# A change to a kernel

A Trainium2 kernel in raw Bass. Each change is traced through the code before it is run; then its result is given, and at the end why.

## The inputs

From the reference program:

~~~python
kernel_name = 'mk_dlrm_tower_d1_rec_r8_0f5ca0'
~~~

The reference program's inputs, by name, type and shape:

~~~text
r_dense_features: float32 [512, 128]
ids: int32 [512, 26]
tbl_0: float32 [125000, 128]
tbl_1: float32 [12500, 128]
tbl_2: float32 [1000, 128]
tbl_3: float32 [1250, 128]
tbl_4: float32 [12500, 128]
tbl_5: float32 [1000, 128]
tbl_6: float32 [1000, 128]
tbl_7: float32 [12500, 128]
tbl_8: float32 [1250, 128]
tbl_9: float32 [1000, 128]
tbl_10: float32 [1250, 128]
tbl_11: float32 [1000, 128]
tbl_12: float32 [1000, 128]
tbl_13: float32 [1000, 128]
tbl_14: float32 [1250, 128]
tbl_15: float32 [12500, 128]
tbl_16: float32 [12500, 128]
tbl_17: float32 [1000, 128]
tbl_18: float32 [1250, 128]
tbl_19: float32 [1250, 128]
tbl_20: float32 [12500, 128]
tbl_21: float32 [12500, 128]
tbl_22: float32 [1000, 128]
tbl_23: float32 [1000, 128]
tbl_24: float32 [12500, 128]
tbl_25: float32 [1000, 128]
W_top1: float32 [607, 512]
b_top1: float32 [512]
W_top2: float32 [512, 256]
b_top2: float32 [256]
W_top3: float32 [256, 1]
~~~

## The kernel

This version passes the check below.

~~~python
from contextlib import ExitStack
import concourse.bass as bass
from concourse import mybir
from concourse.alu_op_type import AluOpType as ALU
P = 128
B = 512
ROWS = [125000, 12500, 1000, 1250, 12500, 1000, 1000, 12500, 1250, 1000, 1250, 1000, 1000, 1000,
        1250, 12500, 12500, 1000, 1250, 1250, 12500, 12500, 1000, 1000, 12500, 1000]
F = len(ROWS)
D = 128
H1, H2 = 512, 256
BT = B // P
SP = 125
SEL = [f for f in range(F) if ROWS[f] == 1000] + [f for f in range(F) if ROWS[f] == 1250][:1]
GAT = [f for f in range(F) if f not in SEL]
NS, NG = len(SEL), len(GAT)
SKS = [ROWS[f] // SP for f in SEL]
SK, SKM = min(SKS), max(SKS)
SPLIT = SP // 16 * 16
AK = 1
VKS = [sk - AK for sk in SKS]
SK_AT = [sum(SKS[:n]) for n in range(NS + 1)]
VK_AT = [sum(VKS[:n]) for n in range(NS + 1)]
DVE_OF = [(n, k) for n in range(NS) for k in range(VKS[n])]
ROW_AT = {SK: 0, SKM: SK}
OH = 8
IB = 7
NI = 5
PICKS = 5
OA = 2
PB = 3
TB = 3
VP = 32
NV = F + 1
COLS = 28
DENSE_AT, SEL_AT, GAT_AT = 0, 1, 1 + NS
VECTOR_OF = [0] + [1 + f for f in SEL] + [1 + f for f in GAT]
TWICE = VP - NV
QV = 4
GROUPS = [(t, a, min(NG, a + QV)) for t in range(BT) for a in range(0, NG, QV)]
GROUPS_OF = [[n for n, group in enumerate(GROUPS) if group[0] == t] for t in range(BT)]
GP = P // 4
NEAR, RUN, FAR = 19, 13, 8
FAR_FIRST = (NEAR * VP - 2, NEAR * VP + NEAR + 1)
PAIRS = NEAR * RUN + 2 * FAR * FAR
KC = 3
CR = PAIRS // KC
KH = H1 // P
MH = H2 // P
BANK = 512
TR, GRAM = 0, 6
Z_BANK, H1_BANKS, H2_BANK = 2, (3, 4), 5
LAST = BT - 1
WARM, PAD = 4, 8
SEL_GROUPS = ((0, 3), (3, 6), (6, 9), (9, 11), (11, 12))
SEL_BANKS = ((2, 3, 4), (5, 6, 7))
GROUP_AT = [j for j, (a, b) in enumerate(SEL_GROUPS) for _ in range(a, b)]
IDS_AT = (5, 6, 7, 0, 1)
def dlrm_tower(nc, x, ids, ids_sel, ids_wide, tables, w_pairs, w_dense, w2, small, y):
    fp32 = mybir.dt.float32
    fp32r = mybir.dt.float32r
    u32 = mybir.dt.uint32
    i32 = mybir.dt.int32
    ACT = mybir.ActivationFunctionType
    with ExitStack() as ctx:
        def sb(name, shape, dt=fp32):
            return ctx.enter_context(nc.sbuf_tensor(name, shape, dt))
        def sem(name):
            return ctx.enter_context(nc.semaphore(name))
        ids_sb = sb("ids_sb", [P, BT, F], u32)
        ids_raw = sb("ids_raw", [NS, B], i32)
        ids_f = sb("ids_f", [P, B], fp32r)
        ids_h = sb("ids_h", [NS, B], mybir.dt.float16)
        pick = sb("pick", [P, NI, SP], fp32r)
        ids_all = sb("ids_all", [P, IB, B], mybir.dt.float16)
        x_sb = sb("x_sb", [P, B])
        emb = sb("emb", [P, BT, NG, D])
        row_int = sb("row_int", [P, SK + SKM], i32)
        row_no = sb("row_no", [P, SK + SKM])
        row_neg = sb("row_neg", [P, SK + SKM])
        part = sb("part", [P, PB, SKM * D])
        table_hi = sb("table_hi", [P, TB, SKM, D], fp32r)
        table_lo = sb("table_lo", [P, TB, SKM, D], fp32r)
        onehot = sb("onehot", [P, OH, B], fp32r)
        onehot_a = sb("onehot_a", [P, OA, B], fp32r)
        vecs = sb("vecs", [P, B, VP])
        gram = sb("gram", [P, 2, COLS * VP])
        picked = sb("picked", [P, PAIRS])
        pairs = sb("pairs", [P, 2, KC, P])
        wp = sb("wp", [P, KC, H1])
        wd = sb("wd", [P, H1])
        w2_sb = sb("w2_sb", [P, KH, H2])
        small_sb = sb("small_sb", [P, KH + 2 * MH])
        h1 = sb("h1", [P, 2, KH, P])
        h2 = sb("h2", [P, 2, MH, P])
        ident = sb("ident", [P, P])
        zeros = sb("zeros", [P, B], mybir.dt.bfloat16)
        ps = ctx.enter_context(nc.psum_tensor("ps", [P, 8 * BANK], fp32))
        def bank(b, n=1):
            return ps[:, b * BANK:(b + n) * BANK]
        def sel_bank(n):
            return SEL_BANKS[GROUP_AT[n] % 2][n - SEL_GROUPS[GROUP_AT[n]][0]]
        y_sb = ids_raw[0:1, :].bitcast(fp32)
        wd_two = part[:, NS % PB, 0:2 * H1].rearrange("p (a n) -> p a n", a=2)
        b1_sb = small_sb[:, 0:KH]
        b2_sb = small_sb[:, KH:KH + MH]
        w3_sb = small_sb[:, KH + MH:KH + 2 * MH]
        ids_in = sem("ids_in")
        ids_sel_in = sem("ids_sel_in")
        x_in = sem("x_in")
        first_part_in = [sem(f"first_part_in{i}") for i in range(2)]
        part_in = [sem(f"part_in{i}") for i in range(PB)]
        weights_in = sem("weights_in")
        emb_in = [sem(f"emb_in{n}") for n in range(len(GROUPS))]
        ident_step = sem("ident_step")
        first_pick_ready = sem("first_pick_ready")
        zeros_ready = sem("zeros_ready")
        ids_f_ready = sem("ids_f_ready")
        row_int_ready = sem("row_int_ready")
        row_no_ready = sem("row_no_ready")
        row_neg_ready = sem("row_neg_ready")
        wd_ready = sem("wd_ready")
        ids_spread = sem("ids_spread")
        ids_kept = sem("ids_kept")
        ids_h_ready = sem("ids_h_ready")
        ids_h_out = sem("ids_h_out")
        ids_wide_in = [sem(f"ids_wide_in{n}") for n in range(NI, NS)]
        hi_ready = sem("hi_ready")
        lo_ready = sem("lo_ready")
        onehot_ready = sem("onehot_ready")
        distance_ready = sem("distance_ready")
        onehot_a_ready = sem("onehot_a_ready")
        onehot_used = sem("onehot_used")
        sel_kept = sem("sel_kept")
        dense_kept = sem("dense_kept")
        twice_kept = sem("twice_kept")
        quad_transposed = sem("quad_transposed")
        quad_kept = sem("quad_kept")
        gram_done = sem("gram_done")
        gram_kept = sem("gram_kept")
        picked_ready = sem("picked_ready")
        last_far_ready = sem("last_far_ready")
        pairs_done = sem("pairs_done")
        pairs_kept = sem("pairs_kept")
        h1_done = sem("h1_done")
        h1_kept_act = sem("h1_kept_act")
        h1_kept_dve = sem("h1_kept_dve")
        h2_done = sem("h2_done")
        h2_kept_act = sem("h2_kept_act")
        h2_kept_dve = sem("h2_kept_dve")
        y_done = sem("y_done")
        y_kept = sem("y_kept")
        y_out = sem("y_out")
        def onehot_use(n, k):
            return SK_AT[n] + k + 1
        def parts_landed(n):
            return 32 * (n // PB + (n % PB > 0))
        def splits(n):
            return n + 2
        def lo_splits(n):
            return 2 * (n + 1)
        def h1_place(t, n):
            if t == LAST and n == KH - 1:
                return bank(TR)[:, 0:P]
            return bank(H1_BANKS[n // 2])[:, n % 2 * P:(n % 2 + 1) * P]
        def h2_place(t, m):
            if m == 0:
                return bank(H2_BANK)[:, 0:P]
            return bank(GRAM + 1)[:, 0:P] if t == LAST else bank(H1_BANKS[1])[:, 2 * P:3 * P]
        def last_pairs_place(k):
            return bank(GRAM if k else Z_BANK)[0:CR, k * P:(k + 1) * P]
        def halves(n):
            return slice(0, SKS[n] // 2), slice(SKS[n] // 2, SKS[n])
        def part_rows(n):
            return part[0:SP, n % PB, 0:SKS[n] * D].rearrange("p (k d) -> p k d", k=SKS[n])
        block = ctx.enter_context(nc.Block())
        @block.sync
        def _(sp):
            def load_rows(n, ks, loaded):
                src = tables[SEL[n]].rearrange("(p k) d -> p k d", k=SKS[n])
                for rows in (slice(0, SPLIT), slice(SPLIT, SP)):
                    sp.dma_start(part_rows(n)[rows, ks, :], src[rows, ks, :]).then_inc(loaded, 16)
            def load_table(n):
                if n >= PB:
                    sp.wait_ge(hi_ready, splits(n - PB))
                    sp.wait_ge(lo_ready, lo_splits(n - PB))
                load_rows(n, slice(0, SKS[n]), part_in[n % PB])
            def spread_wide(n):
                if n >= IB:
                    sp.wait_ge(onehot_used, SK_AT[n - IB + 1])
                sp.dma_start(ids_all[:, n % IB, :], ids_wide[n:n + 1, :].broadcast_to([P, B])).then_inc(ids_wide_in[n - NI], 16)
            sp.dma_start(ids_raw[:, :], ids_sel).then_inc(ids_sel_in, 16)
            load_rows(0, halves(0)[0], first_part_in[0])
            load_rows(0, halves(0)[1], first_part_in[1])
            for n in range(1, 5):
                load_table(n)
            sp.dma_start(x_sb[:, :], x).then_inc(x_in, 16)
            sp.wait_ge(ids_h_ready, 1)
            sp.dma_start(ids_wide, ids_h[:, :]).then_inc(ids_h_out, 16)
            sp.wait_ge(ids_h_out, 16)
            for n in range(NI, NS):
                spread_wide(n)
                load_table(n)
            sp.dma_start(wp[:, :, :], w_pairs.rearrange("k p n -> p k n")).then_inc(weights_in, 16)
            sp.wait_ge(hi_ready, splits(NS - PB))
            sp.wait_ge(lo_ready, lo_splits(NS - PB))
            sp.dma_start(wd_two, w_dense.rearrange("a p n -> p a n")).then_inc(weights_in, 16)
            sp.dma_start(w2_sb[:, :, :], w2.rearrange("(k p) n -> p k n", p=P)).then_inc(weights_in, 16)
            sp.dma_start(small_sb[:, :], small).then_inc(weights_in, 16)
            for t in range(BT):
                sp.wait_ge(y_kept, t + 1)
                sp.dma_start(y[t * P:(t + 1) * P, :].rearrange("n a -> a n"),
                             y_sb[:, t * P:(t + 1) * P]).then_inc(y_out, 16)
            sp.wait_ge(y_out, 16 * BT)
        @block.gpsimd
        def _(pool):
            for sk in (SK, SKM):
                pool.iota(row_int[:, ROW_AT[sk]:ROW_AT[sk] + sk], pattern=[[1, sk]], base=0,
                          channel_multiplier=sk).then_inc(row_int_ready, 1)
            pool.memset(ident[:, :], 0.0).then_inc(ident_step, 1)
            pool.wait_ge(ident_step, 1)
            pool.affine_select(out=ident[:, :], in_=ident[:, :], compare_op=ALU.not_equal, fill=1.0,
                               base=0, pattern=[[-1, P]], channel_multiplier=1).then_inc(ident_step, 1)
            pool.wait_ge(ids_in, 16)
            for n, (t, a, b) in enumerate(GROUPS):
                for i in range(a, b):
                    pool.indirect_dma_start(
                        out=emb[:, t, i, :], out_offset=None, in_=tables[GAT[i]],
                        in_offset=bass.IndirectOffsetOnAxis(ap=ids_sb[:, t, GAT[i]:GAT[i] + 1], axis=0),
                    ).then_inc(emb_in[n], 16)
        @block.tensor
        def _(pe):
            def spread_ids(n):
                if n == 0:
                    pe.wait_ge(ids_f_ready, 1)
                    pe.wait_ge(first_pick_ready, 1)
                nc.tensor.matmul(bank(IDS_AT[n])[0:SP, :], pick[0:NS, n, :], ids_f[0:NS, :],
                                 start=True, stop=True).then_inc(ids_spread, 1)
            def select(n):
                j = GROUP_AT[n]
                if n == SEL_GROUPS[1][0]:
                    pe.wait_ge(ids_kept, 3)
                if j >= 2:
                    pe.wait_ge(sel_kept, j - 1)
                for k in range(SKS[n]):
                    if k in (0, SKS[n] // 2):
                        pe.wait_ge(lo_ready, lo_splits(n) - (k == 0))
                    if k < VKS[n]:
                        c = VK_AT[n] + k
                        pe.wait_ge(onehot_ready, c + 1)
                        hot = onehot[0:SP, c % OH, :]
                    else:
                        c = n * AK + k - VKS[n]
                        pe.wait_ge(onehot_a_ready, c + 1)
                        hot = onehot_a[0:SP, c % OA, :]
                    out = bank(sel_bank(n))
                    nc.tensor.matmul(out, table_hi[0:SP, n % TB, k, :], hot, start=(k == 0), stop=False)
                    nc.tensor.matmul(out, table_lo[0:SP, n % TB, k, :], hot,
                                     start=False, stop=(k == SKS[n] - 1)).then_inc(onehot_used, 1)
                    if n == 0 and k in (1, 4):
                        spread_ids(1 if k == 1 else 2)
            def transpose_quad(n):
                t, a, b = GROUPS[n]
                if n == 0:
                    pe.wait_ge(ident_step, 2)
                    pe.wait_ge(ids_kept, 5)
                pe.wait_ge(emb_in[n], 16 * (b - a))
                if n >= 2:
                    pe.wait_ge(quad_kept, n - 1)
                for i in range(b - a):
                    last = nc.tensor.transpose(bank(TR + n % 2)[:, i * P:(i + 1) * P], emb[:, t, a + i, :], ident[:, :])
                last.then_inc(quad_transposed, 1)
            def gram_half(t, half):
                if half == 0:
                    pe.wait_ge(quad_kept, GROUPS_OF[t][-1] + 1)
                    if t == 0:
                        pe.wait_ge(twice_kept, 2)
                        pe.wait_ge(sel_kept, len(SEL_GROUPS))
                    else:
                        pe.wait_ge(gram_kept, 2 * t)
                for g in range(half * GP // 2, (half + 1) * GP // 2):
                    for s in range(4):
                        c = t * P + s * GP + g
                        last = nc.tensor.matmul(
                            ps[s * VP:(s + 1) * VP, GRAM * BANK + g * VP:GRAM * BANK + g * VP + COLS],
                            vecs[:, c, :], vecs[:, c, 0:COLS], start=True, stop=True)
                if half:
                    last.then_inc(gram_done, 1)
            def transpose_pairs(t):
                pe.wait_ge(picked_ready, 3 * (t + 1))
                if t:
                    pe.wait_ge(pairs_kept, t)
                for k in range(KC):
                    last = nc.tensor.transpose(bank(Z_BANK)[0:CR, k * P:(k + 1) * P],
                                               picked[:, k * CR:(k + 1) * CR], ident[:, :])
                last.then_inc(pairs_done, 1)
            def layer1_dense(t):
                if t == 0:
                    pe.wait_ge(sel_kept, 3)
                    pe.wait_ge(x_in, 16)
                    pe.wait_ge(weights_in, 64)
                    pe.wait_ge(wd_ready, 1)
                else:
                    pe.wait_ge(h1_kept_act, KH // 2 * t)
                    pe.wait_ge(h1_kept_dve, KH // 2 * t)
                    pe.wait_ge(h2_kept_dve, t)
                if t == LAST:
                    pe.wait_ge(quad_kept, len(GROUPS) - 1)
                for n in range(KH):
                    nc.tensor.matmul(h1_place(t, n), wd[:, n * P:(n + 1) * P], x_sb[:, t * P:(t + 1) * P],
                                     start=(n % 2 == 0 or t == LAST and n == KH - 1), stop=False)
            def keep_warm(n, rows=P, cols=B, free=Z_BANK):
                for _ in range(n):
                    nc.tensor.matmul(bank(free)[0:rows, 0:cols], zeros[:, 0:rows], zeros[:, 0:cols],
                                     start=True, stop=True)
            def transpose_last_pairs(part):
                t = LAST
                if part == 0:
                    pe.wait_ge(picked_ready, 3 * t + 1)
                    pe.wait_ge(pairs_kept, t)
                else:
                    pe.wait_ge(last_far_ready, 2)
                for k in range(1) if part == 0 else range(1, KC):
                    last = nc.tensor.transpose(last_pairs_place(k), picked[:, k * CR:(k + 1) * CR], ident[:, :])
                last.then_inc(pairs_done, 1)
            def last_layer1_pairs(part):
                t = LAST
                pe.wait_ge(pairs_kept, t + 1 + part)
                for n in range(KH):
                    for k in range(1) if part == 0 else range(1, KC):
                        last = nc.tensor.matmul(h1_place(t, n), wp[0:CR, k, n * P:(n + 1) * P], pairs[0:CR, t % 2, k, :],
                                                start=False, stop=(k == KC - 1 and n > 0))
                    if part and n:
                        last.then_inc(h1_done, 1)
            def layer1_pairs(t, half):
                pe.wait_ge(pairs_kept, t + 1)
                for n in range(half * KH // 2, (half + 1) * KH // 2):
                    for k in range(KC):
                        last = nc.tensor.matmul(h1_place(t, n), wp[0:CR, k, n * P:(n + 1) * P], pairs[0:CR, t % 2, k, :],
                                                start=False, stop=(k == KC - 1 and n % 2 == 1))
                    if n % 2:
                        last.then_inc(h1_done, 1)
            def layer2(t):
                pe.wait_ge(h1_kept_act, KH // 2 * (t + 1))
                pe.wait_ge(h1_kept_dve, KH // 2 * (t + 1))
                if t:
                    pe.wait_ge(y_kept, t)
                for m in range(MH):
                    for k in range(KH):
                        last = nc.tensor.matmul(h2_place(t, m), w2_sb[:, k, m * P:(m + 1) * P], h1[:, t % 2, k, :],
                                                start=(k == 0), stop=(k == KH - 1))
                    last.then_inc(h2_done, 1)
            def last_layer2():
                t = LAST
                pe.wait_ge(y_kept, t)
                pe.wait_ge(h2_kept_dve, t)
                pe.wait_ge(h1_kept_act, KH // 2 * (t + 1))
                for k in range(KH):
                    if k >= KH // 2:
                        pe.wait_ge(h1_kept_dve, KH // 2 * t + k - KH // 2 + 1)
                    for m in range(MH):
                        last = nc.tensor.matmul(h2_place(t, m), w2_sb[:, k, m * P:(m + 1) * P], h1[:, t % 2, k, :],
                                                start=(k == 0), stop=(k == KH - 1))
                        if k == KH - 1:
                            last.then_inc(h2_done, 1)
            def layer3(t):
                pe.wait_ge(h2_kept_act, t + 1)
                for m in range(MH):
                    if m == 1:
                        pe.wait_ge(h2_kept_dve, t + 1)
                    last = nc.tensor.matmul(bank(H2_BANK)[0:1, 2 * P:3 * P], w3_sb[:, m:m + 1], h2[:, t % 2, m, :],
                                            start=(m == 0), stop=(m == MH - 1))
                last.then_inc(y_done, 1)
            pe.wait_ge(zeros_ready, 1)
            keep_warm(PAD, VP, VP, free=GRAM + 1)
            keep_warm(WARM, free=GRAM + 1)
            spread_ids(0)
            keep_warm(5, free=GRAM + 1)
            pe.wait_ge(hi_ready, 1)
            keep_warm(1, free=GRAM + 1)
            select(0)
            spread_ids(3)
            spread_ids(4)
            select(1)
            select(2)
            transpose_quad(0)
            select(3)
            transpose_quad(1)
            select(4)
            transpose_quad(2)
            select(5)
            select(6)
            transpose_quad(3)
            select(7)
            transpose_quad(4)
            select(8)
            select(9)
            transpose_quad(5)
            select(10)
            select(11)
            layer1_dense(0)
            gram_half(0, 0)
            transpose_quad(6)
            transpose_quad(7)
            transpose_quad(8)
            gram_half(0, 1)
            gram_half(1, 0)
            transpose_pairs(0)
            transpose_quad(9)
            layer1_pairs(0, 0)
            layer1_pairs(0, 1)
            gram_half(1, 1)
            layer2(0)
            transpose_quad(10)
            transpose_pairs(1)
            layer3(0)
            layer1_dense(1)
            layer1_pairs(1, 0)
            transpose_quad(11)
            layer1_pairs(1, 1)
            gram_half(2, 0)
            layer2(1)
            gram_half(2, 1)
            transpose_quad(12)
            layer3(1)
            layer1_dense(2)
            transpose_pairs(2)
            transpose_quad(13)
            layer1_pairs(2, 0)
            layer1_pairs(2, 1)
            layer2(2)
            transpose_quad(14)
            layer3(2)
            layer1_dense(3)
            transpose_quad(15)
            gram_half(3, 0)
            gram_half(3, 1)
            keep_warm(4)
            transpose_last_pairs(0)
            transpose_last_pairs(1)
            last_layer1_pairs(0)
            last_layer1_pairs(1)
            last_layer2()
            layer3(3)
        @block.scalar
        def _(act):
            def keep_ids(n):
                act.wait_ge(ids_spread, n + 1)
                act.activation(ids_all[0:SP, n % IB, :], bank(IDS_AT[n])[0:SP, :], ACT.Copy).then_inc(ids_kept, 1)
            def split_hi(n):
                if n >= TB:
                    act.wait_ge(onehot_used, SK_AT[n - TB + 1])
                act.wait_ge(part_in[n % PB], parts_landed(n))
                act.activation(table_hi[0:SP, n % TB, 0:SKS[n], :], part_rows(n), ACT.Copy).then_inc(hi_ready, 1)
            def split_first_hi(half):
                act.wait_ge(first_part_in[half], 32)
                act.activation(table_hi[0:SP, 0, halves(0)[half], :], part_rows(0)[:, halves(0)[half], :],
                               ACT.Copy).then_inc(hi_ready, 1)
            def one_hots(n):
                if n == 0:
                    act.wait_ge(row_neg_ready, 1)
                if n < NI:
                    act.wait_ge(ids_kept, n + 1)
                else:
                    act.wait_ge(ids_wide_in[n - NI], 16)
                for k in range(VKS[n], SKS[n]):
                    c = n * AK + k - VKS[n]
                    if c >= OA:
                        n_used, a = divmod(c - OA, AK)
                        act.wait_ge(onehot_used, onehot_use(n_used, VKS[n_used] + a))
                    hot = onehot_a[0:SP, c % OA, :]
                    act.activation(hot, ids_all[0:SP, n % IB, :], ACT.Abs,
                                   bias=row_neg[0:SP, ROW_AT[SKS[n]] + k:ROW_AT[SKS[n]] + k + 1]).then_inc(distance_ready, 1)
                    act.wait_ge(distance_ready, c + 1)
                    act.activation(hot, hot.bitcast(fp32), ACT.Relu,
                                   bias=1.0, scale=-1.0).then_inc(onehot_a_ready, 1)
            def keep_selected(j):
                a, b = SEL_GROUPS[j]
                act.wait_ge(onehot_used, SK_AT[b])
                src = ps[:, :].rearrange("p (v c) -> p c v", v=8)
                first = sel_bank(a)
                assert [sel_bank(n) for n in range(a, b)] == [first + i for i in range(b - a)]
                act.activation(vecs[:, :, SEL_AT + a:SEL_AT + b], src[:, :, first:first + b - a],
                               ACT.Copy).then_inc(sel_kept, 1)
            def keep_quad(n):
                t, a, b = GROUPS[n]
                act.wait_ge(quad_transposed, n + 1)
                dst = vecs[:, t * P:(t + 1) * P, GAT_AT + a:GAT_AT + b]
                src = bank(TR + n % 2)[:, 0:(b - a) * P].rearrange("p (v c) -> p c v", v=b - a)
                act.activation(dst, src, ACT.Copy).then_inc(quad_kept, 1)
            def pick_near(t):
                act.wait_ge(gram_kept, 2 * t + 1)
                if t:
                    act.wait_ge(pairs_done, t)
                src = gram[:, t % 2, 1:1 + NEAR * (VP + 1)].rearrange("p (w a) -> p w a", w=NEAR)[:, :, 0:RUN]
                act.activation(picked[:, 0:NEAR * RUN].rearrange("p (w a) -> p w a", w=NEAR), src,
                               ACT.Copy).then_inc(picked_ready, 1)
            def pick_far(t):
                act.wait_ge(gram_kept, 2 * t + 2)
                dst = picked[:, NEAR * RUN:PAIRS].rearrange("p (b w a) -> p b w a", b=2, w=FAR)
                for b, first in enumerate(FAR_FIRST):
                    src = gram[:, t % 2, first:first + FAR * (VP + 1)].rearrange("p (w a) -> p w a", w=FAR)[:, :, 0:FAR]
                    act.activation(dst[:, b, :, :], src, ACT.Copy).then_inc(picked_ready, 1)
            def keep_pairs(t):
                act.wait_ge(pairs_done, t + 1)
                act.activation(pairs[0:CR, t % 2, :, :].rearrange("p k c -> p (k c)"), bank(Z_BANK)[0:CR, 0:KC * P],
                               ACT.Copy).then_inc(pairs_kept, 1)
            def keep_last_pairs(part):
                act.wait_ge(pairs_done, LAST + 1 + part)
                ks = slice(1, KC) if part else slice(0, 1)
                src = bank(GRAM if part else Z_BANK)[0:CR, ks.start * P:ks.stop * P]
                act.activation(pairs[0:CR, LAST % 2, ks, :].rearrange("p k c -> p (k c)"), src,
                               ACT.Copy).then_inc(pairs_kept, 1)
            def keep_h1(t):
                act.wait_ge(h1_done, 2 * t + 1)
                for n in range(KH // 2):
                    act.activation(h1[:, t % 2, n, :], h1_place(t, n), ACT.Relu,
                                   bias=b1_sb[:, n:n + 1]).then_inc(h1_kept_act, 1)
            def keep_h2(t):
                act.wait_ge(h2_done, 2 * t + 1)
                act.activation(h2[:, t % 2, 0, :], h2_place(t, 0), ACT.Relu, bias=b2_sb[:, 0:1]).then_inc(h2_kept_act, 1)
            def keep_y(t):
                act.wait_ge(y_done, t + 1)
                act.activation(y_sb[:, t * P:(t + 1) * P], bank(H2_BANK)[0:1, 2 * P:3 * P],
                               ACT.Copy).then_inc(y_kept, 1)
            act.dma_start(ids_sb[:, :, :], ids).then_inc(ids_in, 16)
            keep_ids(0)
            split_first_hi(0)
            split_first_hi(1)
            keep_ids(1)
            split_hi(1)
            one_hots(0)
            keep_ids(2)
            split_hi(2)
            keep_ids(3)
            one_hots(1)
            keep_ids(4)
            split_hi(3)
            one_hots(2)
            split_hi(4)
            one_hots(3)
            keep_selected(0)
            keep_quad(0)
            split_hi(5)
            one_hots(4)
            keep_quad(1)
            split_hi(6)
            one_hots(5)
            keep_quad(2)
            split_hi(7)
            one_hots(6)
            keep_selected(1)
            split_hi(8)
            one_hots(7)
            keep_quad(3)
            split_hi(9)
            one_hots(8)
            keep_quad(4)
            split_hi(10)
            one_hots(9)
            keep_selected(2)
            split_hi(11)
            one_hots(10)
            keep_quad(5)
            one_hots(11)
            keep_selected(3)
            keep_selected(4)
            keep_quad(6)
            keep_quad(7)
            keep_quad(8)
            pick_near(0)
            pick_far(0)
            keep_pairs(0)
            keep_quad(9)
            act.wait_ge(weights_in, 64)
            keep_h1(0)
            pick_near(1)
            pick_far(1)
            keep_h2(0)
            keep_quad(10)
            keep_pairs(1)
            keep_y(0)
            keep_quad(11)
            keep_h1(1)
            keep_h2(1)
            keep_quad(12)
            pick_near(2)
            pick_far(2)
            keep_y(1)
            keep_pairs(2)
            keep_quad(13)
            keep_h1(2)
            keep_h2(2)
            keep_quad(14)
            keep_y(2)
            keep_quad(15)
            pick_near(3)
            keep_last_pairs(0)
            keep_last_pairs(1)
            keep_h1(3)
            keep_h2(3)
            keep_y(3)
        @block.vector
        def _(dve):
            def split_lo(n, half):
                dve.wait_ge(hi_ready, half + 1 if n == 0 else splits(n))
                if n >= TB and half == 0:
                    dve.wait_ge(onehot_used, SK_AT[n - TB + 1])
                ks = halves(n)[half]
                dve.tensor_tensor(table_lo[0:SP, n % TB, ks, :], part_rows(n)[:, ks, :],
                                  table_hi[0:SP, n % TB, ks, :].bitcast(fp32), ALU.subtract).then_inc(lo_ready, 1)
            def one_hot(n, k):
                if k == 0:
                    if n < NI:
                        dve.wait_ge(ids_kept, n + 1)
                    else:
                        dve.wait_ge(ids_wide_in[n - NI], 16)
                c = VK_AT[n] + k
                if c >= OH:
                    dve.wait_ge(onehot_used, onehot_use(*DVE_OF[c - OH]))
                row = ROW_AT[SKS[n]] + k
                dve.tensor_scalar(onehot[0:SP, c % OH, :], ids_all[0:SP, n % IB, :], row_no[0:SP, row:row + 1], None,
                                  ALU.is_equal).then_inc(onehot_ready, 1)
            def keep_dense():
                dve.wait_ge(x_in, 16)
                dve.tensor_copy(vecs[:, :, DENSE_AT], x_sb[:, :]).then_inc(dense_kept, 1)
            def keep_twice(a, b):
                if a == 0:
                    dve.wait_ge(dense_kept, 1)
                dve.wait_ge(sel_kept, GROUP_AT[b - 2] + 1)
                dve.tensor_copy(vecs[:, :, NV + a:NV + b], vecs[:, :, a:b]).then_inc(twice_kept, 1)
            def keep_gram(t):
                dve.wait_ge(gram_done, t + 1)
                if t >= 2:
                    dve.wait_ge(picked_ready, 3 * (t - 1))
                for w in (slice(0, NEAR), slice(NEAR, COLS)):
                    dve.transpose(gram[:, t % 2, w.start * VP:w.stop * VP].rearrange("p (w i) -> p w i", i=VP),
                                  bank(GRAM, 2).rearrange("p (g w) -> p w g", w=VP)[:, w, :]).then_inc(gram_kept, 1)
            def keep_h1(t):
                for n in range(KH // 2, KH):
                    dve.wait_ge(h1_done, 2 * t + 2 + (t == LAST and n == KH - 1))
                    dve.tensor_scalar(h1[:, t % 2, n, :], h1_place(t, n),
                                      b1_sb[:, n:n + 1], 0.0, ALU.add, ALU.max).then_inc(h1_kept_dve, 1)
            def keep_h2(t):
                dve.wait_ge(h2_done, 2 * t + 2)
                dve.tensor_scalar(h2[:, t % 2, 1, :], h2_place(t, 1), b2_sb[:, 1:2], 0.0,
                                  ALU.add, ALU.max).then_inc(h2_kept_dve, 1)
            def pick_last_far():
                dve.wait_ge(gram_kept, 2 * BT)
                dst = picked[:, NEAR * RUN:PAIRS].rearrange("p (b w a) -> p b w a", b=2, w=FAR)
                for b, first in enumerate(FAR_FIRST):
                    src = gram[:, LAST % 2, first:first + FAR * (VP + 1)].rearrange("p (w a) -> p w a", w=FAR)[:, :, 0:FAR]
                    dve.tensor_copy(dst[:, b, :, :], src).then_inc(last_far_ready, 1)
            def fill_pick(a, b, ready):
                dve.tensor_copy(pick[0:NS, a:b, :], ident[0:NS, a:b].rearrange("p (n a) -> p n a", a=1).broadcast_to(
                    [NS, b - a, SP])).then_inc(ready, 1)
            dve.memset(zeros[:, :], 0.0).then_inc(zeros_ready, 1)
            dve.wait_ge(row_int_ready, 2)
            dve.tensor_copy(row_no[:, :], row_int[:, :]).then_inc(row_no_ready, 1)
            dve.tensor_scalar(row_neg[:, :], row_int[:, :], -1.0, None, ALU.mult).then_inc(row_neg_ready, 1)
            dve.wait_ge(ident_step, 2)
            fill_pick(0, PICKS, first_pick_ready)
            dve.wait_ge(ids_sel_in, 16)
            dve.tensor_copy(ids_f[0:NS, :], ids_raw[:, :]).then_inc(ids_f_ready, 1)
            dve.tensor_copy(ids_h[:, :], ids_raw[:, :]).then_inc(ids_h_ready, 1)
            dve.wait_ge(row_no_ready, 1)
            one_hot(0, 0)
            one_hot(0, 1)
            split_lo(0, 0)
            one_hot(0, 2)
            split_lo(0, 1)
            for k in range(3, VKS[0]):
                one_hot(0, k)
            split_lo(1, 0)
            split_lo(1, 1)
            for n in range(1, NS):
                for k in range(VKS[n]):
                    one_hot(n, k)
                    if k == VKS[n] - 3 and n < NS - 1:
                        split_lo(n + 1, 0)
                if n < NS - 1:
                    split_lo(n + 1, 1)
                if n == 7:
                    keep_dense()
                if n == NS - 1:
                    keep_twice(0, 2)
            dve.wait_ge(weights_in, 64)
            dve.tensor_tensor(wd[:, :], wd_two[:, 0, :], wd_two[:, 1, :], ALU.add).then_inc(wd_ready, 1)
            keep_twice(2, TWICE)
            keep_gram(0)
            keep_h1(0)
            keep_gram(1)
            keep_h2(0)
            keep_h1(1)
            keep_h2(1)
            keep_gram(2)
            keep_h1(2)
            keep_h2(2)
            keep_gram(3)
            pick_last_far()
            keep_h1(3)
            keep_h2(3)
def pair_rows():
    import numpy as np
    zero = 607
    vector_at = [VECTOR_OF[p % NV] for p in range(VP)]
    rows = np.full((KC, P), zero)
    taken = set()
    near = [1 + w * (VP + 1) + a for w in range(NEAR) for a in range(RUN)]
    far = [first + w * (VP + 1) + a for first in FAR_FIRST for w in range(FAR) for a in range(FAR)]
    for n, z in enumerate(near + far):
        w, i = divmod(z, VP)
        a, b = sorted((vector_at[w], vector_at[i]))
        if a == b or (a, b) in taken:
            continue
        taken.add((a, b))
        rows[n // CR, n % CR] = D + b - 1 if a == 0 else D + F + (a - 1) * F - a * (a - 1) // 2 + (b - a - 1)
    assert len(taken) == NV * (NV - 1) // 2
    return rows
def kernel(**inputs):
    import numpy as np
    import concourse.bacc as bacc
    from concourse.bass_utils import run_bass_kernel_spmd
    nc = bacc.Bacc("TRN2", target_bir_lowering=False, num_devices=1)
    w1 = np.asarray(inputs["W_top1"])
    padded = np.concatenate([w1, np.zeros((1, H1), w1.dtype)])
    small = np.concatenate([np.asarray(inputs["b_top1"]).reshape(KH, P), np.asarray(inputs["b_top2"]).reshape(MH, P),
                            np.asarray(inputs["W_top3"]).reshape(MH, P)]).T
    data = {"x": np.asarray(inputs["r_dense_features"]).T, "ids": np.asarray(inputs["ids"]).reshape(BT, P, F).transpose(1, 0, 2),
            "ids_sel": np.asarray(inputs["ids"])[:, SEL].T}
    data.update({f"tbl_{f}": inputs[f"tbl_{f}"] for f in range(F)})
    data.update(w_pairs=padded[pair_rows()], w_dense=np.stack([w1[:D], w1[-D:]]),
                w2=inputs["W_top2"], small=small)
    arrays, aps = {}, {}
    for name, value in data.items():
        a = np.ascontiguousarray(value)
        arrays[f"in_{name}"] = a.view(np.uint32) if name == "ids" else a
        a = arrays[f"in_{name}"]
        aps[name] = nc.dram_tensor(f"in_{name}", a.shape, mybir.dt.from_np(a.dtype), kind="ExternalInput").ap()
    y = nc.dram_tensor("out_y", (B, 1), mybir.dt.float32, kind="ExternalOutput").ap()
    ids_wide = nc.dram_tensor("ids_wide", (NS, B), mybir.dt.float16, kind="Internal").ap()
    dlrm_tower(nc, aps["x"], aps["ids"], aps["ids_sel"], ids_wide, [aps[f"tbl_{f}"] for f in range(F)], aps["w_pairs"],
               aps["w_dense"], aps["w2"], aps["small"], y)
    r = run_bass_kernel_spmd(nc, [arrays], core_ids=[0])
    return r.results[0]["out_y"]
~~~

## The check

Each version is built for the chip and then run in the instruction-level simulator with its race detector on. The run must end, and the outputs must be finite and agree with the reference within bounds. A version can fail by a data race, a semaphore race, a deadlock, NaN or inf, wrong values, a read of memory that it has not written, or a refusal by the build. The simulator fills memory that was never written with NaN and refuses most reads of bytes that still belong to an earlier tile.

## Change 1, to the kernel above

~~~diff
--- before.py
+++ after.py
@@ -17,13 +17,16 @@
 SKS = [ROWS[f] // SP for f in SEL]
 SK, SKM = min(SKS), max(SKS)
 SPLIT = SP // 16 * 16
-AK = 1
-VKS = [sk - AK for sk in SKS]
+AKS = [1, 1, 1, 1, 1, 1, 1, 1, 1, 1, 2, 2]
+VKS = [sk - ak for sk, ak in zip(SKS, AKS)]
 SK_AT = [sum(SKS[:n]) for n in range(NS + 1)]
 VK_AT = [sum(VKS[:n]) for n in range(NS + 1)]
+AK_AT = [sum(AKS[:n]) for n in range(NS + 1)]
 DVE_OF = [(n, k) for n in range(NS) for k in range(VKS[n])]
+ACT_OF = [(n, k) for n in range(NS) for k in range(VKS[n], SKS[n])]
 ROW_AT = {SK: 0, SKM: SK}
 OH = 8
+PAUSED = 10
 IB = 7
 NI = 5
 PICKS = 5
@@ -250,7 +253,7 @@
                         pe.wait_ge(onehot_ready, c + 1)
                         hot = onehot[0:SP, c % OH, :]
                     else:
-                        c = n * AK + k - VKS[n]
+                        c = AK_AT[n] + k - VKS[n]
                         pe.wait_ge(onehot_a_ready, c + 1)
                         hot = onehot_a[0:SP, c % OA, :]
                     out = bank(sel_bank(n))
@@ -277,6 +280,7 @@
                         pe.wait_ge(twice_kept, 2)
                         pe.wait_ge(sel_kept, len(SEL_GROUPS))
                     else:
+                        pe.wait_ge(sel_kept, len(SEL_GROUPS) + 1)
                         pe.wait_ge(gram_kept, 2 * t)
                 for g in range(half * GP // 2, (half + 1) * GP // 2):
                     for s in range(4):
@@ -397,13 +401,13 @@
             select(9)
             transpose_quad(5)
             select(10)
+            transpose_quad(6)
             select(11)
+            transpose_quad(7)
+            gram_half(0, 0)
+            gram_half(0, 1)
             layer1_dense(0)
-            gram_half(0, 0)
-            transpose_quad(6)
-            transpose_quad(7)
             transpose_quad(8)
-            gram_half(0, 1)
             gram_half(1, 0)
             transpose_pairs(0)
             transpose_quad(9)
@@ -427,17 +431,18 @@
             transpose_pairs(2)
             transpose_quad(13)
             layer1_pairs(2, 0)
+            transpose_quad(14)
             layer1_pairs(2, 1)
+            transpose_quad(15)
+            gram_half(3, 0)
             layer2(2)
-            transpose_quad(14)
+            gram_half(3, 1)
             layer3(2)
             layer1_dense(3)
-            transpose_quad(15)
-            gram_half(3, 0)
-            gram_half(3, 1)
-            keep_warm(4)
+            keep_warm(2)
             transpose_last_pairs(0)
             transpose_last_pairs(1)
+            keep_warm(2, free=TR + 1)
             last_layer1_pairs(0)
             last_layer1_pairs(1)
             last_layer2()
@@ -464,24 +469,26 @@
                 else:
                     act.wait_ge(ids_wide_in[n - NI], 16)
                 for k in range(VKS[n], SKS[n]):
-                    c = n * AK + k - VKS[n]
+                    c = AK_AT[n] + k - VKS[n]
                     if c >= OA:
-                        n_used, a = divmod(c - OA, AK)
-                        act.wait_ge(onehot_used, onehot_use(n_used, VKS[n_used] + a))
+                        act.wait_ge(onehot_used, onehot_use(*ACT_OF[c - OA]))
                     hot = onehot_a[0:SP, c % OA, :]
                     act.activation(hot, ids_all[0:SP, n % IB, :], ACT.Abs,
                                    bias=row_neg[0:SP, ROW_AT[SKS[n]] + k:ROW_AT[SKS[n]] + k + 1]).then_inc(distance_ready, 1)
                     act.wait_ge(distance_ready, c + 1)
                     act.activation(hot, hot.bitcast(fp32), ACT.Relu,
                                    bias=1.0, scale=-1.0).then_inc(onehot_a_ready, 1)
-            def keep_selected(j):
+            def keep_selected(j, cs=slice(0, B)):
                 a, b = SEL_GROUPS[j]
                 act.wait_ge(onehot_used, SK_AT[b])
                 src = ps[:, :].rearrange("p (v c) -> p c v", v=8)
                 first = sel_bank(a)
                 assert [sel_bank(n) for n in range(a, b)] == [first + i for i in range(b - a)]
-                act.activation(vecs[:, :, SEL_AT + a:SEL_AT + b], src[:, :, first:first + b - a],
+                act.activation(vecs[:, cs, SEL_AT + a:SEL_AT + b], src[:, cs, first:first + b - a],
                                ACT.Copy).then_inc(sel_kept, 1)
+            def keep_dense():
+                act.wait_ge(x_in, 16)
+                act.activation(vecs[:, :, DENSE_AT], x_sb[:, :], ACT.Copy).then_inc(dense_kept, 1)
             def keep_quad(n):
                 t, a, b = GROUPS[n]
                 act.wait_ge(quad_transposed, n + 1)
@@ -563,13 +570,15 @@
             one_hots(10)
             keep_quad(5)
             one_hots(11)
+            keep_dense()
             keep_selected(3)
-            keep_selected(4)
             keep_quad(6)
+            keep_selected(4, slice(0, P))
+            keep_selected(4, slice(P, B))
             keep_quad(7)
-            keep_quad(8)
             pick_near(0)
             pick_far(0)
+            keep_quad(8)
             keep_pairs(0)
             keep_quad(9)
             act.wait_ge(weights_in, 64)
@@ -590,10 +599,10 @@
             keep_pairs(2)
             keep_quad(13)
             keep_h1(2)
+            keep_quad(14)
+            keep_quad(15)
             keep_h2(2)
-            keep_quad(14)
             keep_y(2)
-            keep_quad(15)
             pick_near(3)
             keep_last_pairs(0)
             keep_last_pairs(1)
@@ -618,12 +627,11 @@
                 c = VK_AT[n] + k
                 if c >= OH:
                     dve.wait_ge(onehot_used, onehot_use(*DVE_OF[c - OH]))
+                if n >= PAUSED:
+                    dve.wait_ge(onehot_ready, c)
                 row = ROW_AT[SKS[n]] + k
                 dve.tensor_scalar(onehot[0:SP, c % OH, :], ids_all[0:SP, n % IB, :], row_no[0:SP, row:row + 1], None,
                                   ALU.is_equal).then_inc(onehot_ready, 1)
-            def keep_dense():
-                dve.wait_ge(x_in, 16)
-                dve.tensor_copy(vecs[:, :, DENSE_AT], x_sb[:, :]).then_inc(dense_kept, 1)
             def keep_twice(a, b):
                 if a == 0:
                     dve.wait_ge(dense_kept, 1)
@@ -680,13 +688,10 @@
                         split_lo(n + 1, 0)
                 if n < NS - 1:
                     split_lo(n + 1, 1)
-                if n == 7:
-                    keep_dense()
-                if n == NS - 1:
-                    keep_twice(0, 2)
+            keep_twice(0, 2)
+            keep_twice(2, TWICE)
             dve.wait_ge(weights_in, 64)
             dve.tensor_tensor(wd[:, :], wd_two[:, 0, :], wd_two[:, 1, :], ALU.add).then_inc(wd_ready, 1)
-            keep_twice(2, TWICE)
             keep_gram(0)
             keep_h1(0)
             keep_gram(1)
~~~

### Trace

**Step 1. The hunks.**
- Constants: `AKS` gives one ACT one-hot per table for n<10 and two for n=10,11; `AK_AT`, `ACT_OF` and `PAUSED = 10` are new.
- `select`: the `onehot_a` index becomes `AK_AT[n] + k - VKS[n]`.
- `gram_half`, t>0: adds a wait for `sel_kept` 6.
- PE order near t=0: quads 6 and 7 move earlier, and both gram halves precede `layer1_dense(0)`.
- PE tail: quads 14 and 15 and `gram_half(3,*)` move up around `layer2(2)`; `keep_warm` splits into 2 on bank 2 and 2 on bank 1.
- ACT: `one_hots` indexing changes, `keep_selected` takes a column slice, `keep_dense` arrives, group 4 is kept in two pieces, and `keep_quad(6,8,14,15)` move.
- DVE: an `onehot_ready` wait for n>=10, `keep_dense` removed, `keep_twice` moved ahead of the weights wait.

**Step 2. Do the new indices agree on both sides?** Eleven tables have 1000 rows and one has 1250, so NS=12 and SKS is 8 eleven times, then 10. VKS is 7 for n<10, then 6 and 8. `AK_AT` is 0..10 for n<=10, and `AK_AT[11]`=12. `VK_AT[10]`=70, `VK_AT[11]`=76. `ACT_OF` holds (0,7)…(9,7),(10,6),(10,7),(11,8),(11,9).
- First: n=0, k=7, c=0, slot 0, no wait.
- Middle: n=5, c=5, slot 1, waits for `onehot_use(3,7)`=32.
- Late: n=10, c=10,11, slots 0,1, waiting on (8,7)=72 and (9,7)=80. n=11, c=12,13, waiting on (10,6)=87 and (10,7)=88.

PE increments `onehot_used` once per k in that same order and uses the same c. `row_neg` columns reach 8+9=17 of 18. Producer and consumer match.

**Step 3. Can the two-deep `onehot_a` ring deadlock?** ACT `one_hots(11)` needs `select(10)` complete. `select(10)` needs c=10,11, which ACT issues before `keep_quad(5)`, and that needs quad 5, which PE issues before `select(10)`. Between `select(10)` and `select(11)` PE now runs quad 6, waiting `emb_in[6]` and `quad_kept` 5, met by `keep_quad(4)` before `one_hots(9)`. GpSimd waits only for `ids_in`, an ACT-issued load. No cycle.

**Step 4. DVE one-hots.** c=70 waits `onehot_ready` 70, the number of its own earlier increments; c=83 waits 83. `onehot` slot reuse for c=76..83 waits on c=68..75, from (9,5) to (10,5), all selected before table 11. `k == VKS[n] - 3` gives k=3 for n=10, so `split_lo(11,0)` is still issued; its `hi_ready` 13 comes from `split_hi(11)`, ahead of `one_hots(10)`. The added wait can only delay.

**Step 5. `keep_dense` on ACT: who orders `vecs[:, :, 0]`?** ACT waits `x_in` 16, writes, and increments `dense_kept`. DVE `keep_twice(0, 2)` waits `dense_kept` 1 and `sel_kept` 1; `keep_twice(2, TWICE)` waits `sel_kept` 2, which covers sel vectors 0..3. PE `gram_half(0,0)` waits `twice_kept` 2, thus dense is behind it transitively. DVE lost its `x_in` wait, but no DVE instruction reads `x_sb` now. ACT reaches `keep_dense` after `one_hots(11)`, which needs no `keep_twice`. An ACT copy from SBUF to SBUF in fp32 is legal.

**Step 6. Group 4 in two pieces: does 5 still mean enough?** `sel_kept` becomes 1..4 for groups 0..3, 5 for column 12 of samples 0..127, and 6 for samples 128..511. All six come from ACT, whose queue is strict FIFO. `gram_half(0,*)` reads c = 0..127 only, so 5 suffices. `gram_half(1,0)` and later wait 6. The second piece writes samples outside what gram 0 reads.

Bank 2 is the question: the second piece reads it, and `transpose_pairs(0)` writes it. The latter follows `gram_half(1,0)` on PE, which has waited for 6. Before that PE touches banks 1 (quad 7), 6,7 (gram), 3,4 (dense) and 0 (quad 8). Under the Trainium skill's PSUM page, different engines in one bank and quadrant collide; none do here. Group 2 in banks 3,4 is covered by `sel_kept` 3, group 3 in bank 6 and group 1 in bank 7 by the wait for 5.

**Step 7. Order around t=0, as a cycle check.** PE: quad 7 waits `quad_kept` 6 from `keep_quad(5)`; gram 0 waits `quad_kept` 4, `twice_kept` 2, `sel_kept` 5. ACT: `keep_selected(3)`, `keep_quad(6)`, piece one, piece two, `keep_quad(7)`: each needs only `select` or quads already issued before gram 0. DVE then waits the weights, writes `wd`, runs `keep_gram(0)`; SP's weight loads need splits up to table 11, done earlier. `pick_near(0)` and `pick_far(0)` need `gram_kept` 1 and 2. PE `layer1_dense(0)` needs `wd_ready`, available without ACT. Quad 8 waits `quad_kept` 7. `gram_half(1,0)` waits `quad_kept` 8, raised before `pick_near(0)`, and `gram_kept` 2, which protects banks 6,7. `keep_quad(8)` after `pick_far(0)` blocks nothing it waits on. It runs through.

**Step 8. The tail as a cycle check.** Quad 14 waits `quad_kept` 13 and quad 15 waits 14, met by `keep_quad(12)` and `keep_quad(13)`. ACT then runs `keep_h1(2)` (`h1_done` 5, from `layer1_pairs(2,0)`, before quad 14), `keep_quad(14)`, `keep_quad(15)`. `gram_half(3,0)` waits `quad_kept` 16 and `gram_kept` 6 from `keep_gram(2)`, which precedes DVE `keep_h1(2)`. `layer2(2)` then waits `h1_kept_*` 6 and `y_kept` 2 (`keep_y(1)`, before `keep_pairs(2)`). `keep_h2(2)` on both engines follows `h2_done` 5 and 6; DVE reaches `keep_gram(3)` with `gram_done` 4 from `gram_half(3,1)`. `layer3(2)` and `layer1_dense(3)` then have their inputs. No wait points forward.

**Step 9. Tail banks.** `layer2(2)` writes banks 5 and 4 between gram halves in 6,7. DVE reads `h2_place(2,1)` in bank 4 while PE works in 7; `layer1_dense(3)` reopens bank 4 only after `h2_kept_dve` 3. It writes bank 0, whose reader, `keep_quad(14)`, is covered by the wait for `quad_kept` 15.

`keep_warm(2)` on bank 2 follows `pairs_kept` 3. The new `keep_warm(2, free=TR + 1)` writes bank 1: its last reader, `keep_quad(15)`, is behind `quad_kept` 16. The PSUM page says `first_mm` clears bits over its own bank and quadrants, so the open accumulations in banks 3, 4 and 0 keep theirs.

Bank 6 for the last transposes waits `last_far_ready` 2, after both reads of gram 3; bank 7 for `last_layer2` lies later still.

**Step 10. `picked` and `gram` reuse.** `pick_last_far` overwrites what `transpose_pairs(2)` read; it follows `gram_kept` 8, hence `gram_done` 4, and PE finishes matmuls in program order. `keep_gram(3)` overwrites slot 1 after `picked_ready` 6, meaning the picks of t=1. Both remain ordered.

**Step 11. Weighing.** No fault was found. The riskiest access is PE's write to bank 2 in `transpose_pairs(0)` against the late second piece of `keep_selected(4)`; `pe.wait_ge(sel_kept, len(SEL_GROUPS) + 1)` in `gram_half(1,0)` closes it. The forecast is a pass.

Verdict before the run: it passes the check (chance of passing: 93 in 100).

### Result

The version passed the check. It also gave the right result on a Trainium2 chip.

## Why change 1 passed

A near version failed with a data race:

~~~text
PsumBankConflict: PSUM bank conflict (core 0): Activation READ(ps) and the earlier PE WRITE(ps) both use PSUM bank 2, partitions 0-31, and nothing orders them: the earlier instruction is PE instruction #882 and engine Activation is only synchronized with PE instructions through #879.
Prior Instruction I-1407 :  PE Matmult out=[dt.float32@ps_set+1024:[[4096, 128], [1, 512]]] in=[dt.bfloat16@zeros_set:[[512, 128], [1, 512]], dt.bfloat16@zeros_set:[[512, 128], [1, 128]]] start_tensor_calc=True stop_tensor_calc=True tile_size=(128, 128) tile_position=(0, 0) 
[cut]
~~~

From that version to this one:

~~~diff
--- before.py
+++ after.py
@@ -440,7 +440,8 @@
             layer3(2)
             layer1_dense(3)
+            keep_warm(2)
             transpose_last_pairs(0)
-            keep_warm(3)
             transpose_last_pairs(1)
+            keep_warm(2, free=TR + 1)
             last_layer1_pairs(0)
             last_layer1_pairs(1)
~~~

The easiest place to break is bank 2 in the PE tail. `keep_warm` defaults to `Z_BANK`, which is 2. `transpose_last_pairs(0)` also writes bank 2, and ACT's `keep_last_pairs(0)` reads it once `pairs_done` reaches 4.

The near version put `keep_warm(3)` between the two transposes, so PE wrote bank 2 after the increment that released the read. The message reports exactly that kind of pair: an Activation read of bank 2, ordered only through PE #879, against PE write #882. The gap of three fits three warm matmuls, so #879 is likely the transpose. The message does not name the ACT line; it is likely `keep_last_pairs(0)`.

Here `keep_warm(2)` stands before `transpose_last_pairs(0)`. Its earlier reader, `keep_pairs(2)`, is closed by `pe.wait_ge(pairs_kept, t + 1)` in `layer1_pairs(2, 0)`. Its later reader waits for the transpose, and the PSUM page states that PE matmuls complete in program order. The later warm-up goes to `free=TR + 1`, bank 1. Its last reader, `keep_quad(15)`, is behind `quad_kept` 16 in `gram_half(3, 0)`.

The deciding rule, that two engines may not touch one bank and quadrant unordered, comes from the PSUM page and the message.

The trace in hindsight. Step 9 decided it: it checked `keep_warm(2)` on bank 2 against `pairs_kept` 3 and the bank 1 matmuls against `quad_kept` 16. It left out the next reader of bank 2, `keep_last_pairs(0)`, and so never said why the second warm-up must leave that bank; step 11 ranked another access as riskiest.

Step 7 is false in "SP's weight loads need splits up to table 11": the waits are `splits(NS - PB)` and `lo_splits(NS - PB)`, and NS - PB = 9, so table 9, with values 11 and 20. It is also false in "available without ACT": DVE adds `wd` after `keep_twice(0, 2)`, which waits for `dense_kept` from ACT's `keep_dense`, and SP loads `wd_two` after its wait on `hi_ready`, which ACT raises too. Those ACT increments need only PE work issued before `layer1_dense(0)`, so the order it argued still holds. Step 3 is inexact in "GpSimd waits only for `ids_in`": it also waits for `ident_step` 1, which its own memset raises.

The simulator pass agrees with the closed deadlock checks of steps 3, 7 and 8. No step rested on left-out lines.

To carry over. When PE warm-up matmuls are moved or given another bank, check both the last reader of that bank before them and any reader already released by an earlier PE increment, since writes issued after that increment are not ordered with it unless PE has since waited for that reader.
